# A change to a kernel

A Trainium2 kernel in raw Bass. Each change is traced through the code before it is run; then its result is given, and at the end why.

## The inputs

From the reference program:

~~~python
kernel_name = 'mk_conv_preact_d2_conv_nchw512_r4_e65bf3'
~~~

The reference program's inputs, by name, type and shape:

~~~text
x: float32 [32, 128, 56, 56]
L0_conv_w_offset: float32 [3, 1, 3]
L0_conv_w_deform: float32 [1, 1, 3]
L0_conv_b_deform: float32 [1]
L1_conv_k1_w: float32 [64, 128]
L1_conv_k1_b: float32 [64]
L1_conv_k1_g: float32 [64]
L1_conv_k1_be: float32 [64]
L1_conv_k1_m: float32 [64]
L1_conv_k1_v: float32 [64]
L1_conv_k2_w: float32 [64, 64]
L1_conv_k2_b: float32 [64]
L1_conv_k2_g: float32 [64]
L1_conv_k2_be: float32 [64]
L1_conv_k2_m: float32 [64]
L1_conv_k2_v: float32 [64]
L1_conv_q1_w: float32 [64, 128]
L1_conv_q1_b: float32 [64]
L1_conv_q1_g: float32 [64]
L1_conv_q1_be: float32 [64]
L1_conv_q1_m: float32 [64]
L1_conv_q1_v: float32 [64]
L1_conv_q2_w: float32 [64, 64]
L1_conv_q2_b: float32 [64]
L1_conv_q2_g: float32 [64]
L1_conv_q2_be: float32 [64]
L1_conv_q2_m: float32 [64]
L1_conv_q2_v: float32 [64]
L1_conv_v_w: float32 [64, 128]
L1_conv_v_b: float32 [64]
L1_conv_w_w: float32 [128, 64]
L1_conv_w_b: float32 [128]
~~~

## The kernel

This version passes the check below. Parts that the changes do not touch are left out, as marked.

~~~python
from contextlib import ExitStack
import concourse.bass as bass
from concourse import mybir
F32 = mybir.dt.float32
F32R = mybir.dt.float32r
I32 = mybir.dt.int32
ALU = mybir.AluOpType
ACT = mybir.ActivationFunctionType
AX = mybir.AxisListType
P = 128
NIMG = 32
ROUND = 4
ROUNDS = (NIMG - 4) // ROUND
H = W = 56
HALO = 4
HD = 64
GN = 4
EPS = 1e-5
NEG = -1e30
LN3 = 1.0986122886681098
TAPS = 3
UNITS = 7
STRIPS = 7
SIDE = 8
UPIX = SIDE * SIDE
SPIX = UNITS * UPIX
CHUNKS = 7
BLOCKS = 8
COLUMNS = 7
PROWS = H + 2 * HALO
BPIX = PROWS * SIDE
PAIRS = 4
KEYS = 4 * UPIX
TILES = 25
BATCH = 448
RAWPIX = H * W
RAWS = 4
RING = 5
EPAIRS = (TILES + 1) // 2
ESTRIPS = 4
SCALE, TRANSPOSE, CONTEXT, FINAL = 1, 3, 5, 6
G_SLOT = [-10, -6, -3, 1, 5, 8, 11]
RELU_FIRST = (0, 3)
QUERIES_LATER = (0, 2, 3, 6)
X1_SLOT = [-3, 2, 3, 9, 10, 14, 17]
V_SLOT = [-8, -7, -4, -1, 4, 7, 10]
CH = dict(aggr=12, p1=12, c1=13, d1=14, p3=15, c3=19, d4=20, a4=21, p4=21, d6=25,
          a6=25, d7=26, p7=26, c4=28, d9=28, p11=31, pw=32, c6=36, d13=37)
FIRST_UP = (3, 3, 2)
CH_OF = {0: dict(CH, d6=22), 1: dict(CH, d6=29, a6=29, d7=30, p7=30, c4=31, d9=31, p11=33, pw=34)}
STATS_1 = {4: (0,), 5: (1,), 6: (2,), 8: (3,), 10: (4,), 12: (5, 6)}
STATS = {-3: (0,), 2: (1,), 4: (2,), 6: (3,), 8: (4,), 10: (5,), 11: (6,)}
LOAD = 19
STORE = 13
PIECES = 4
AWAKE = {CH["c3"]: 9, CH["c4"]: 5}
CHAIN_READS = ((2, "d1"), (4, "d4"), (13, "d9"), (15, "d13"))
N_DG, N_PG, N_CG, N_AG = 15, 32, 4, 4
def half_tile(h):
    return divmod(h, UNITS)
def last_tile(s):
    return (UNITS * s + UNITS - 1) // 2
def special(t):
    return t < TILES - 1 and half_tile(2 * t)[0] != half_tile(2 * t + 1)[0]
# ... lines 65 to 78 left out
def outside(t):
    return beyond(2 * t) + ("lower",) + beyond(2 * t + 1)
KINDS = []
# ... lines 82 to 84 left out
class Image:
    def __init__(self, offset, register=None):
        self.offset, self.register = offset, register
    def __add__(self, n):
        return Image(self.offset + n, self.register)
    def exists(self):
        return self.register is not None or 0 <= self.offset < NIMG
    def parity(self):
        return self.offset % 2
    def index(self):
        return self.offset if self.register is None else self.register * ROUND + self.offset
class Event:
    def __init__(self, sem, per, step=1):
        self.sem, self.per, self.step = sem, per, step
        self.before, self.here = 0, 0
    def next(self, n=1):
        self.here += n
        return self.sem
    def count(self, m, k):
        return max(0, m.offset // self.step * self.per + k - self.before)
    def end_part(self, rounds):
        self.before += self.here * rounds
        self.here = 0
def g_slots(m):
    return [at - (FIRST_UP[g] if m.offset == 0 and g < len(FIRST_UP) else 0) for g, at in enumerate(G_SLOT)]
def ch(m):
    return CH_OF.get(m.offset, CH)
def lagged(n, t, lag):
    return (n, t - lag) if t >= lag else (n + -1, t - lag + TILES)
def slots(first, last, drain=0, register=None):
    for o in range(first, last + 1):
        for t in range(TILES):
            yield Image(o, register), t
    for t in range(drain):
        yield Image(last + 1, register), t
def build(nc, x, par, w1, w2, wv, wo, bo, bv, wg, out):
    with ExitStack() as ctx:
        def sb(name, shape, dt=F32):
            return ctx.enter_context(nc.sbuf_tensor(name, shape, dt))
        def sem(name):
            return ctx.enter_context(nc.semaphore(name))
        ident = sb("ident", [P, P])
        ones = sb("ones", [P, P])
        group_avg = sb("group_avg", [P, P])
# ... lines 129 to 140 left out
        within = sb("within", [P, 2, 16])
        cells = sb("cells", [P, 4, KEYS])
        mask = sb("mask", [P, 2, 2, SIDE, SIDE])
        keep = sb("keep", [P, len(KINDS), KEYS])
        par_s = sb("par_s", [P, 2, 5])
        bn_s = sb("bn_s", [P, 2])
# ... lines 147 to 158 left out
        woT = sb("woT", [P, P])
        wvoT = sb("wvoT", [P, P])
        bv_row = sb("bv_row", [P, P])
        wobv = sb("wobv", [P, P])
        raw = sb("raw", [P, RAWS, RAWPIX])
        xb = sb("xb", [P, PAIRS, CHUNKS, 2, UPIX])
        w1x = sb("w1x", [P, 2, P])
        b1x = sb("b1x", [P, 2])
        hid = sb("hid", [P, SPIX])
        qq = sb("qq", [P, TILES, P])
        kk = sb("kk", [P, BLOCKS, BPIX])
        ksp = sb("ksp", [P, 3, 2, 2 * UPIX])
        v = sb("v", [P, STRIPS, CHUNKS, P])
        v_last = sb("v_last", [P, 4, P])
        e = sb("e", [P, RING, KEYS])
        zmin = sb("zmin", [P, RING])
        zs = sb("zs", [P, RING])
        rz = sb("rz", [P, RING])
        eT = sb("eT", [P, ESTRIPS * UNITS * 2 * UPIX])
        stats = sb("stats", [P, UNITS, 6])
        spread_s = sb("spread_s", [P, GN])
        of_x = sb("of_x", [P, 2 + GN])
        of_x1 = sb("of_x1", [P, 2 + GN])
        in_x = sb("in_x", [P, 2 + GN])
        in_x1 = sb("in_x1", [P, 2 + GN])
        squares = sb("squares", [P, GN])
        g1 = sb("g1", [P, 48])
        hats = sb("hats", [P, TAPS, 2, P])
        hat_sum = sb("hat_sum", [P, P])
        diag = sb("diag", [P, P])
        pooled_row = sb("pooled_row", [P, P])
        junk = sb("junk", [P, P])
        ps_s = [ctx.enter_context(nc.psum_tensor(f"ps_s{i}", [P, 512], F32)) for i in range(2)]
        ps_t = [ctx.enter_context(nc.psum_tensor(f"ps_t{i}", [P, 512], F32)) for i in range(2)]
        ps_o = [ctx.enter_context(nc.psum_tensor(f"ps_o{i}", [P, 512], F32)) for i in range(2)]
        ps_p = ctx.enter_context(nc.psum_tensor("ps_p", [P, 512], F32))
        ps_v = ctx.enter_context(nc.psum_tensor("ps_v", [P, 512], F32))
        def strip_of(m, s):
            return raw[:, m.offset % RAWS, :].rearrange(
                "p (r c) -> p r c", c=W)[:, :, SIDE * s:SIDE * (s + 1)]
        in_par, in_w = sem("in_par"), sem("in_w")
        g_const = sem("g_const")
        g_bn = sem("g_bn")
        v_bn = sem("v_bn")
        in_wg = sem("in_wg")
        x_piece = [sem(f"x_piece{i}") for i in range(PIECES - 1)]
        g_zs = sem("g_zs")
        v_mask = sem("v_mask")
        a_zero = sem("a_zero")
        v_zero = sem("v_zero")
        v_w = sem("v_w")
        t_w = sem("t_w")
        t_vo = sem("t_vo")
        v_tab = sem("v_tab")
        a_hats = sem("a_hats")
        g_keep = sem("g_keep")
        N_ID = 2
        N_IOTA = N_ID + 1 + 4
        N_BAND = N_IOTA + 3 + 4
        events = []
        def event(name, per, step=1):
            events.append(Event(sem(name), per, step))
            return events[-1]
        x_in = [event("x_in0", 16, 2), event("x_in1", 16, 2)]
        stored = [event("stored0", 16, 2), event("stored1", 16, 2)]
        s_done = event("s_done", TILES)
        z_done = event("z_done", TILES)
        e_done = event("e_done", TILES)
        rz_done = event("rz_done", TILES)
        n_done = event("n_done", TILES)
        t_done = event("t_done", TILES)
        eT_done = event("eT_done", EPAIRS)
        c_done = event("c_done", TILES)
        o_done = event("o_done", STRIPS)
        h_ps = event("h_ps", STRIPS)
        h_done = event("h_done", STRIPS)
        qk_ps = event("qk_ps", STRIPS)
        q_done = event("q_done", STRIPS)
        k_done = event("k_done", STRIPS)
        k_copied = [event("k_copied0", 16 * 10), event("k_copied1", 16 * 3)]
        v_ps = event("v_ps", COLUMNS)
        v_done = event("v_done", COLUMNS)
        v_copied = event("v_copied", 16 * 10)
        xb_done = event("xb_done", COLUMNS)
        x1_done = event("x1_done", STRIPS)
        bs_done = event("bs_done", UNITS)
        dg, pg, cg, ag = event("dg", N_DG), event("pg", N_PG), event("cg", N_CG), event("ag", N_AG)
        K_COPIES = [1, 1, 3, 1, 3, 1, 3]
        def copies(g):
            return 16 * sum(K_COPIES[i] for i in range(g % 2, g + 1, 2))
        def items_at(n, t):
            for m, rel in ((n, t), (n + 1, t - TILES)):
                if m.exists():
                    yield m, rel
        def chain_at(n, t):
            for m, rel in ((n + 1, t + TILES), (n + 2, t), (n + 3, t - TILES)):
                if m.exists():
                    yield m, rel
        D, SQ, VE, R, T0, ROOT, POS, ZS, EX, RG, SQ1, VE1, R1, BM, M1G = (
            0, 1, 2, 3, 4, 5, 6, 9, 10, 12, 15, 16, 17, 18, 20)
        MEAN, VAR, APART = 0, 1, 2
        X_A, X_B, Y_A, Y_B = 24, 28, 32, 36
        def col(c, n=1):
            return g1[:, c:c + n]
        def moment(a, c, n=1):
            return a[:, c:c + n]
        def images(first, last, drain=0, register=None):
            with nc.Block() as block:
                @block.sync
                def _(sp):
                    sp.dma_start(par_s[:], par.rearrange("p (a b) -> p a b", a=2)).then_inc(in_par, 16)
                    sp.dma_start(wg_s[:], wg.partition_broadcast(P)).then_inc(in_wg, 16)
                    def load(m):
                        sp.wait_ge(stored[m.parity()].sem, stored[m.parity()].count(m + -4, 16))
                        sp.wait_ge(x_in[m.parity()].sem, x_in[m.parity()].count(m + -2, 16))
                        if m.offset == 0:
                            for i in range(PIECES):
                                pixels = slice(2 * BATCH * i, min(2 * BATCH * (i + 1), RAWPIX))
                                sp.dma_start(raw[:, 0, pixels], x[m.index(), :, pixels]).then_inc(
                                    x_piece[i] if i < PIECES - 1 else x_in[0].next(16), 16)
                            return
                        if m.offset == 1:
                            sp.wait_ge(in_w, 7 * 16)
                        sp.dma_start(raw[:, m.offset % RAWS, :],
                                     x[m.index(), :, :]).then_inc(x_in[m.parity()].next(16), 16)
                    def store(m):
                        sp.wait_ge(o_done.sem, o_done.count(m, STRIPS))
                        sp.dma_start(out[m.index(), :, :],
                                     raw[:, m.offset % RAWS, :]
                                     ).then_inc(stored[m.parity()].next(16), 16)
                    def keys(m, g):
                        copied = k_copied[g % 2]
                        sp.wait_ge(k_done.sem, k_done.count(m, g + 1))
                        sp.wait_ge(copied.sem, copied.count(m, copies(g - 2) if g >= 2 else 0))
                        blocks = slice(g, g + 1 if g < STRIPS - 1 else g + 2)
                        sp.dma_start(kk[HD:P, blocks, 0:BPIX - UPIX],
                                     kk[0:HD, blocks, UPIX:BPIX]).then_inc(copied.next(16), 16)
                        if g >= 2 and g % 2 == 0:
                            s = g - 2
                            sp.dma_start(ksp[0:HD, s // 2, :, :],
                                         kk[0:HD, s:s + 2, BPIX - 2 * UPIX:BPIX]).then_inc(copied.next(16), 16)
                            sp.dma_start(ksp[HD:P, s // 2, :, :],
                                         kk[0:HD, s + 1:s + 3, 0:2 * UPIX]).then_inc(copied.next(16), 16)
                    def values(m, s):
                        sp.wait_ge(v_done.sem, v_done.count(m, min(s + 3, COLUMNS)))
                        sp.wait_ge(v_copied.sem, v_copied.count(m, 32 * (s // 2)))
                        sp.dma_start(v[0:HD, s, :, :], v[HD:P, s - 1, :, :]).then_inc(v_copied.next(16), 16)
                        if s < STRIPS - 2:
                            sp.dma_start(v[HD:P, s, :, :], v[0:HD, s + 1, :, :]).then_inc(v_copied.next(16), 16)
                            return
                        for to in (v[HD:P, s, :, :], v[0:HD, s + 1, :, :]):
                            sp.dma_start(to[:, 0:CHUNKS:2, :], v_last[0:HD, :, :]).then_inc(v_copied.next(16), 16)
                            sp.dma_start(to[:, 1:CHUNKS:2, :], v_last[HD:P, 0:CHUNKS // 2, :]
                                         ).then_inc(v_copied.next(16), 16)
                        sp.dma_start(v[HD:P, s + 1, :, :], v[0:HD, 0, :, :]).then_inc(v_copied.next(16), 16)
                    def slot(n, t):
                        if t == (LOAD if n.offset != -1 else 0) and (n + 3).exists():
                            load(n + 3)
                        for m, rel in items_at(n, t):
                            for g, at in enumerate(g_slots(m)):
                                if rel == at + 2:
                                    keys(m, g)
                            for s in (1, 3, 5):
                                if rel == V_SLOT[min(s + 2, COLUMNS - 1)] + 1:
                                    values(m, s)
                        if t == (STORE if n.exists() else FINAL) and (n + -1).exists():
                            store(n + -1)
                    for n, t in slots(first, last, drain, register):
                        slot(n, t)
                    for transfers in x_in + stored + k_copied + [v_copied]:
                        sp.wait_ge(transfers.sem, transfers.here)
                @block.tensor
                def _(pe):
                    def scores(n, t):
                        s, u = half_tile(2 * t)
                        if special(t):
                            pe.wait_ge(k_copied[0].sem, k_copied[0].count(n, copies(s + 2)))
                            pe.wait_ge(q_done.sem, q_done.count(n, s + 2))
                            window = ksp[:, s // 2, :, :]
                        else:
                            if u < 2:
                                g = min(s + 1, STRIPS - 1)
                                pe.wait_ge(k_copied[g % 2].sem, k_copied[g % 2].count(n, copies(g)))
                                pe.wait_ge(k_copied[(g - 1) % 2].sem, k_copied[(g - 1) % 2].count(n, copies(g - 1)))
                                pe.wait_ge(q_done.sem, q_done.count(n, s + 1))
                            window = kk[:, s:s + 2, UPIX * u:UPIX * (u + 2)]
                        i = (TILES * n.parity() + t) % 2
                        pe.wait_ge(z_done.sem, z_done.count(n, t - 1))
                        nc.tensor.matmul(ps_s[i][:, 0:KEYS].rearrange("p (s h k) -> p h s k", s=2, h=2), qq[:, t, :],
                                         window.rearrange("p h (s k) -> p h s k", s=2),
                                         start=True, stop=True).then_inc(s_done.next(), 1)
                    def transposed(n, t):
                        j = t // 2
                        o = ps_t[(EPAIRS * n.parity() + j) % 2]
                        pe.wait_ge(n_done.sem, n_done.count(n, t + 1))
                        if t % 2 == 0:
                            pe.wait_ge(eT_done.sem, eT_done.count(n, j - 1))
                        base = KEYS * (t % 2)
                        for i in range(2):
                            last = nc.tensor.transpose(
                                o[:, base:base + KEYS].rearrange("p (a s k) -> p s a k", a=2, s=2)[:, i],
                                e[:, t % RING, P * i:P * (i + 1)], ident[:])
                        last.then_inc(t_done.next(), 1)
                    def context(n, t):
                        pe.wait_ge(eT_done.sem, eT_done.count(n, t // 2 + 1))
                        for h in (2 * t, 2 * t + 1):
                            s, u = half_tile(h)
                            if s == STRIPS:
                                continue
                            if u == 0:
                                continue
                            if u == 1:
                                pe.wait_ge(o_done.sem, o_done.count(n, s - 1))
                                if s in (0, 2, 4):
                                    pe.wait_ge(v_done.sem, v_done.count(n, s + 2))
                                else:
                                    pe.wait_ge(v_copied.sem, v_copied.count(n, {1: 32, 3: 64, 5: 160, 6: 160}[s]))
                            o = ps_o[(STRIPS * n.parity() + s) % 2]
                            base = 2 * UNITS * (s % ESTRIPS)
                            last = nc.tensor.matmul(o[:, UPIX * (u - 1):UPIX * (u + 1)], v[:, s, u, :],
                                                    eT[:, UPIX * (base + 2 * u - 1):UPIX * (base + 2 * u + 1)],
                                                    start=(u == 1), stop=False, skip_group_check=True)
                            if u == UNITS - 1:
                                rim = eT[:, UPIX * base:UPIX * (base + 2 * UNITS)].rearrange("p (n k) -> p n k", k=UPIX)
                                last = nc.tensor.matmul(
                                    o[:, 0:SPIX].rearrange("p (n k) -> p n k", k=UPIX)[:, 0:UNITS:UNITS - 1, :],
                                    v[:, s, 0, :], rim[:, 0:2 * UNITS:2 * UNITS - 1, :], start=False, stop=True,
                                    skip_group_check=True)
                        last.then_inc(c_done.next(), 1)
                    def hidden(m, g):
                        if g == 0:
                            pe.wait_ge(pg.sem, pg.count(m, 32))
                        pe.wait_ge(q_done.sem, q_done.count(m, g))
                        pe.wait_ge(k_done.sem, k_done.count(m, g))
                        nc.tensor.matmul(ps_p[:, 0:SPIX].rearrange("p (r c) -> p r c", c=SIDE), w1x[:, m.parity(), :],
                                         strip_of(m, g), start=True, stop=True).then_inc(h_ps.next(), 1)
                    def query_and_key(m, g):
                        pe.wait_ge(h_done.sem, h_done.count(m, g + 1))
                        nc.tensor.matmul(ps_p[:, 0:SPIX], w2T[:], hid[:], start=True,
                                         stop=True).then_inc(qk_ps.next(), 1)
                    def values(m, b):
                        i = b // 2
                        pe.wait_ge(v_done.sem, v_done.count(m, b))
                        pe.wait_ge(xb_done.sem, xb_done.count(m, min(2 * i + 2, COLUMNS)))
                        held = [k for k, at in CHAIN_READS if ch(m + 2)[at] <= V_SLOT[b]]
                        if held and (m + 2).exists():
                            pe.wait_ge(dg.sem, dg.count(m + 2, max(held)))
                        if (m + 1).exists():
                            held = [k for k, at in CHAIN_READS if ch(m + 1)[at] <= V_SLOT[b] + TILES]
                            pe.wait_ge(dg.sem, dg.count(m + 1, max(held, default=0)))
                        held = [k for k, at in CHAIN_READS if ch(m)[at] <= V_SLOT[b] + 2 * TILES]
                        pe.wait_ge(dg.sem, dg.count(m, max(held)))
                        for j in range(4 if b % 2 == 0 else CHUNKS - 4):
                            pixels = xb[:, i, 4 * (b % 2) + j, :, :].rearrange("p h k -> p (h k)")
                            last = nc.tensor.matmul(ps_v[:, P * j:P * (j + 1)], pixels,
                                                    wvoT[:], start=True, stop=True)
                        last.then_inc(v_ps.next(), 1)
                    def chain(m, at):
                        if at in (ch(m)["c1"], ch(m)["c3"], ch(m)["c4"], ch(m)["c6"]):
                            banks = sum(v_at <= at - TILES for v_at in V_SLOT)
                            if banks:
                                pe.wait_ge(v_done.sem, v_done.count(m + -1, banks))
                            else:
                                banks = sum(v_at <= at for v_at in V_SLOT)
                                pe.wait_ge(v_done.sem, v_done.count(m + -2, banks))
                        if at == ch(m)["c1"]:
                            pe.wait_ge(g_const, N_BAND)
                            pe.wait_ge(dg.sem, dg.count(m, 1))
                            pe.wait_ge(pg.sem, pg.count(m, 1))
                            nc.tensor.matmul(ps_v[:, 0:2 + GN], group_avg[:], of_x[:], start=True,
                                             stop=True).then_inc(cg.next(), 1)
                        if at == ch(m)["c3"]:
                            pe.wait_ge(pg.sem, pg.count(m, 8))
                            nc.tensor.matmul(ps_v[:, 8:8 + P], ones[:], diag[:], start=True, stop=True).then_inc(cg.next(), 1)
                        if at == ch(m)["c4"]:
                            pe.wait_ge(pg.sem, pg.count(m, 21))
                            nc.tensor.matmul(ps_v[:, 0:2 + GN], group_avg[:], of_x1[:], start=True,
                                             stop=True).then_inc(cg.next(), 1)
                        if at == ch(m)["c6"]:
                            pe.wait_ge(pg.sem, pg.count(m, 31))
                            nc.tensor.matmul(ps_v[:, 0:1], w1T[:], col(Y_B + m.parity()), start=True,
                                             stop=True).then_inc(cg.next(), 1)
                    def tables(t):
                        if t == CH["c1"] + 1:
                            pe.wait_ge(g_const, N_ID)
                            pe.wait_ge(v_w, 3)
                            nc.tensor.transpose(ps_p[:, 0:P], w1_s[:], ident[:])
                            nc.tensor.transpose(ps_p[:, P:2 * P], w2_s[:], ident[:])
                            nc.tensor.transpose(ps_p[:, 2 * P:3 * P], wo_s[:], ident[:]).then_inc(t_w, 1)
                        if t == CH["c1"] + 3:
                            pe.wait_ge(v_tab, 3)
                            pe.wait_ge(dg.sem, dg.count(Image(0), 2))
                            nc.tensor.matmul(ps_v[:, 0:P], wv_s[0:HD, :], woT[0:HD, :], start=True, stop=True)
                            nc.tensor.matmul(ps_v[:, P:2 * P], bv_row[0:HD, :], woT[0:HD, :], start=True,
                                             stop=True).then_inc(t_vo, 1)
                        if t == CH["c3"]:
                            pe.wait_ge(v_tab, 5)
                    def awake(count):
                        for _ in range(count):
                            nc.tensor.matmul(ps_s[0][:, 0:TAPS * P], ident[:], band[:].rearrange("p a b -> p (a b)"),
                                             start=True, stop=True)
                    def slot(n, t):
                        if n.offset == first + 1:
                            tables(t)
                        if n.exists():
                            scores(n, t)
                        m, k = lagged(n, t, TRANSPOSE)
                        if m.exists():
                            transposed(m, k)
                        for m, rel in items_at(n, t):
                            for g, at in enumerate(g_slots(m)):
                                if rel == at:
                                    hidden(m, g)
                            if rel in V_SLOT:
                                values(m, V_SLOT.index(rel))
                        m, k = lagged(n, t, CONTEXT)
                        if m.exists():
                            context(m, k)
                        for m, rel in items_at(n, t):
                            for g, at in enumerate(g_slots(m)):
                                if rel == at + 1:
                                    query_and_key(m, g)
                        for m, at in chain_at(n, t):
                            chain(m, at)
                            if m.offset == 0 and at in AWAKE:
                                awake(AWAKE[at])
                    for n, t in slots(first, last, drain, register):
                        slot(n, t)
                @block.scalar
                def _(act):
                    act.wait_ge(v_zero, 2)
                    for s, d in ((w1_s[:], w1), (w2_s[0:HD, 0:HD], w2[0:HD, :]), (w2_s[HD:P, HD:P], w2[HD:P, :]),
                                 (wo_s[:], wo), (bv_s[:], bv), (wv_s[:], wv), (bo_s[:], bo)):
                        act.dma_start(s, d).then_inc(in_w, 16)
                    for to in (qq[:].rearrange("p a b -> p (a b)"), kk[:].rearrange("p a b -> p (a b)"),
                               xb[:, PAIRS - 1, CHUNKS // 2, 1, :]):
                        nc.scalar.activation(to, zero[:].to_broadcast([P, to.shape[1]]),
                                             ACT.Copy).then_inc(a_zero, 1)
                    act.wait_ge(g_zs, 1)
                    act.wait_ge(a_zero, 2)
                    def exponentials(n, t):
                        i = t % RING
                        act.wait_ge(z_done.sem, z_done.count(n, t + 1))
                        act.wait_ge(rz_done.sem, rz_done.count(n, t + 1 - RING))
                        nc.scalar.activation(e[:, i, :], e[:, i, :], ACT.Exp, bias=zmin[:, i:i + 1], scale=-1.0,
                                             accum_out=zs[:, i:i + 1]).then_inc(e_done.next(), 1)
                    def copy(n, j):
                        last = min(2 * j + 1, TILES - 1)
                        act.wait_ge(t_done.sem, t_done.count(n, last + 1))
                        h = 4 * j
                        s = half_tile(h)[0]
                        if s >= ESTRIPS:
                            act.wait_ge(c_done.sem, c_done.count(n, 2 * j + 2 - ESTRIPS * UNITS // 2))
                        else:
                            act.wait_ge(c_done.sem, c_done.count(n + -1, min(TILES, 2 * j + 2 + ESTRIPS * UNITS // 2)))
                        base = 2 * UPIX * (h % (ESTRIPS * UNITS))
                        size = 4 * 2 * UPIX if last == 2 * j + 1 else 2 * UPIX
                        nc.scalar.activation(eT[:, base:base + size], ps_t[(EPAIRS * n.parity() + j) % 2][:, 0:size],
                                             ACT.Copy).then_inc(eT_done.next(), 1)
                    def hidden(m, g):
                        act.wait_ge(h_ps.sem, h_ps.count(m, g + 1))
                        if g == 0:
                            act.wait_ge(dg.sem, dg.count(m, 15))
                        act.wait_ge(qk_ps.sem, qk_ps.count(m, g))
                        nc.scalar.activation(hid[:], ps_p[:, 0:SPIX], ACT.Relu,
                                             bias=b1x[:, m.parity():m.parity() + 1]).then_inc(h_done.next(), 1)
                    def queries(m, g):
                        act.wait_ge(qk_ps.sem, qk_ps.count(m, g + 1))
                        act.wait_ge(s_done.sem, s_done.count(m + -1, last_tile(g) + 1))
                        src = ps_p[0:HD, 0:SPIX].rearrange("p (u k) -> p u k", k=UPIX)
                        first = UNITS * g // 2
                        for b in range(2):
                            units = range((b + g) % 2, UNITS, 2)
                            at = (UNITS * g + units[0]) // 2
                            last = nc.scalar.activation(
                                qq[HD * b:HD * (b + 1), at:at + len(units), UPIX * b:UPIX * (b + 1)],
                                src[:, units[0]:UNITS:2, :], ACT.Relu, bias=bn_t[0:HD, 1:2])
                        last.then_inc(q_done.next(), 1)
                    def keys(m, g):
                        act.wait_ge(qk_ps.sem, qk_ps.count(m, g + 1))
                        act.wait_ge(s_done.sem, s_done.count(m + -1, last_tile(min(g + 1, STRIPS - 1)) + 1))
                        a = kk[0:HD, g, HALO * SIDE + HALO:HALO * SIDE + HALO + 1]
                        to = bass.AP(a.tensor, a.offset, [list(a.ap[0]), [BPIX - HALO, 2], [SIDE, H], [1, HALO]])
                        src = ps_p[HD:P, 0:SPIX].rearrange("p (r h c) -> p h r c", h=2, c=HALO)
                        nc.scalar.activation(to, src, ACT.Relu, bias=bn_t[HD:P, 1:2]).then_inc(k_done.next(), 1)
                    def slot(n, t):
                        m, k = lagged(n, t, TRANSPOSE)
                        if m.exists() and (k % 2 == 1 or k == TILES - 1):
                            copy(m, k // 2)
                        for m, rel in items_at(n, t):
                            for g in RELU_FIRST:
                                if rel == g_slots(m)[g]:
                                    hidden(m, g)
                        if n.exists():
                            exponentials(n, t)
                        for m, rel in items_at(n, t):
                            for g, at in enumerate(g_slots(m)):
                                if rel == at and g not in RELU_FIRST:
                                    hidden(m, g)
                                if rel == at + 1:
                                    keys(m, g)
                                if rel == at + (2 if g in QUERIES_LATER else 1):
                                    queries(m, g)
                        for m, at in chain_at(n, t):
                            if at == ch(m)["a4"]:
                                act.wait_ge(dg.sem, dg.count(m, 9))
                                act.wait_ge(pg.sem, pg.count((m + -1), 15))
                                for k in range(TAPS):
                                    nc.scalar.activation(hats[:, k, 0, :], iota_f[:], ACT.Abs, bias=col(POS + k),
                                                         scale=-1.0).then_inc(ag.next(), 1)
                                for k in range(TAPS) if m.offset == 0 else ():
                                    act.wait_ge(ag.sem, ag.count(m, k + 1))
                                    nc.scalar.activation(hats[:, k, 1, :], hats[:, k, 0, :], ACT.Relu, bias=ones[:, 0:1],
                                                         scale=-1.0).then_inc(a_hats, 1)
                            if at == ch(m)["a6"]:
                                act.wait_ge(dg.sem, dg.count(m, 10))
                                nc.scalar.activation(col(EX), col(ZS), ACT.Exp, bias=nbd[:, 0:1],
                                                     scale=-1.0).then_inc(ag.next(), 1)
                    for n, t in slots(first, last, drain, register):
                        slot(n, t)
                @block.gpsimd
                def _(gp):
                    n = [0]
                    def done(instruction):
                        n[0] += 1
                        instruction.then_inc(g_const, 1)
                        gp.wait_ge(g_const, n[0])
                    done(gp.memset(ident[:], 0.0))
                    done(gp.affine_select(out=ident[:], in_=ident[:], compare_op=ALU.not_equal, fill=1.0,
                                          base=0, pattern=[[-1, P]], channel_multiplier=1))
                    done(gp.memset(ones[:], 1.0))
                    gp.wait_ge(in_par, 16)
# ... lines 591 to 593 left out
                    gp.tensor_tensor(bn_w[:, 1, :], bn_w[:, 0, :], mhalf[:], ALU.pow).then_inc(g_bn, 1)
                    done(gp.iota(iota_i[:], pattern=[[1, P]], base=0, channel_multiplier=0))
                    done(gp.tensor_copy(iota_f[:], iota_i[:]))
                    done(gp.iota(base_i[:], pattern=[[1, TAPS]], base=-1, channel_multiplier=1))
                    done(gp.tensor_copy(base_f[:], base_i[:]))
                    g3 = group_avg[:].rearrange("p (a b) -> p a b", b=GN)
                    done(gp.memset(group_avg[:], 1.0 / GN))
                    done(gp.affine_select(out=g3, in_=g3, compare_op=ALU.is_ge, fill=0.0, base=0,
                                          pattern=[[-GN, P // GN], [0, GN]], channel_multiplier=1))
                    done(gp.affine_select(out=g3, in_=g3, compare_op=ALU.is_ge, fill=0.0, base=GN - 1,
                                          pattern=[[GN, P // GN], [0, GN]], channel_multiplier=-1))
                    done(gp.memset(band[:], 0.0))
                    for j in range(TAPS):
                        done(gp.affine_select(out=band[:, j, :], in_=band[:, j, :], compare_op=ALU.not_equal,
                                              fill=1.0, base=1 - j, pattern=[[-1, P]], channel_multiplier=1))
                    assert n[0] == N_BAND
                    gp.memset(zs[:], 1.0).then_inc(g_zs, 1)
# ... lines 611 to 625 left out
                    def chain(m, at):
                        def steps(first, *instructions):
                            for i, make in enumerate(instructions):
                                gp.wait_ge(pg.sem, pg.count(m, first + i))
                                make().then_inc(pg.next(), 1)
                        def rsqrt(to, ve, t):
                            return (lambda: gp.tensor_tensor(to, ve, mhalf[:, 0:1], ALU.pow),
                                    lambda: gp.tensor_scalar(t, to, to, ve, ALU.mult, ALU.mult),
                                    lambda: gp.tensor_scalar(t, t, -0.5, 1.5, ALU.mult, ALU.add),
                                    lambda: gp.tensor_tensor(to, to, t, ALU.mult))
                        def variance(to, square, of):
                            return lambda: gp.tensor_scalar(to, square, moment(of, VAR), EPS, ALU.add, ALU.add)
# ... lines 638 to 643 left out
                        if at == ch(m)["p3"]:
                            gp.wait_ge(dg.sem, dg.count(m, 3))
                            steps(1, variance(col(VE), col(SQ), in_x),
                                  lambda: gp.tensor_tensor(col(D), moment(of_x, MEAN), moment(in_x, MEAN), ALU.subtract),
                                  *rsqrt(col(R), col(VE), col(T0)),
                                  lambda: gp.tensor_scalar(diag[:], ident[:], col(D), col(R), ALU.mult, ALU.mult),
                                  lambda: gp.tensor_tensor(col(ROOT), col(VE), col(R), ALU.mult))
                        if at == ch(m)["p4"] and m.offset == 0:
# ... lines 652 to 654 left out
                            def tap(k):
                                far, hat = hats[:, k, 0, :], hats[:, k, 1, :]
                                return (lambda: gp.tensor_scalar(hat, far, -1.0, 1.0, ALU.mult, ALU.add),
                                        lambda: gp.tensor_scalar(hat, hat, 0.0, wg_s[:, 9 + k:10 + k], ALU.max, ALU.mult))
# ... lines 659 to 688 left out
                    def shifted(m, s):
                        gp.wait_ge(h_ps.sem, h_ps.count(m, s + 1))
                        gp.wait_ge(xb_done.sem, xb_done.count(m, min(s + 2, COLUMNS)))
                        to = strip_of(m, s)
                        gp.tensor_scalar(to, to, col(X_A + m.offset % RAWS), col(X_B + m.parity()), ALU.mult,
                                         ALU.add).then_inc(x1_done.next(), 1)
                    def spread(m, b):
                        i, half = divmod(b, 2)
                        if b == 0:
                            gp.wait_ge(pg.sem, pg.count(m, 31))
                            gp.wait_ge(x_in[m.parity()].sem, x_in[m.parity()].count(m, 16))
                            if m.offset == 0:
                                for piece in x_piece:
                                    gp.wait_ge(piece, 16)
                        gp.wait_ge(v_ps.sem, v_ps.count(m + -1, min(2 * i + 2, COLUMNS)))
                        rows = raw[:, m.offset % RAWS, :].rearrange("p (r c) -> p r c", c=W)
                        if b == COLUMNS - 1:
# ... lines 706 to 713 left out
                        for cs, at in parts:
                            for k, rs, src in ((0, slice(0, HALO), rows[:, H - HALO:H, at]),
# ... lines 716 to 718 left out
                                last = gp.tensor_scalar(to[:, k, rs, cs], src, col(Y_A + m.parity()),
                                                        col(Y_B + m.parity()), ALU.mult, ALU.add)
                        last.then_inc(xb_done.next(), 1)
                    def slot(n, t):
                        for m, at in chain_at(n, t):
                            chain(m, at)
                        if n.offset == first + 1 and t == CH["p3"] + 1:
                            borders()
                        for m, rel in items_at(n, t):
                            for b in range(COLUMNS):
                                if rel == V_SLOT[b // 2 * 2] - 6 + b % 2:
                                    spread(m, b)
                            if rel in X1_SLOT:
                                shifted(m, X1_SLOT.index(rel))
# ... lines 733 to 735 left out
                def _(dve):
# ... lines 737 to 741 left out
                    def bn(instruction):
                        made_so_far[0] += 1
                        instruction.then_inc(v_bn, 1)
                        dve.wait_ge(v_bn, made_so_far[0])
# ... lines 746 to 760 left out
                    def made(instruction):
                        mask_steps[0] += 1
                        instruction.then_inc(v_mask, 1)
                        dve.wait_ge(v_mask, mask_steps[0])
# ... lines 765 to 788 left out
                        def cross(k, a, op):
                            for i in range(2):
                                rows = a[:, 0, SIDE * i:SIDE * (i + 1)].unsqueeze(1).unsqueeze(3).to_broadcast(outer)
                                columns = a[:, 1, :].rearrange("p (h c) -> p h c", h=2).unsqueeze(2).to_broadcast(outer)
                                to = cells[:, k, P * i:P * (i + 1)].rearrange("p (h r c) -> p h r c", h=2, r=SIDE)
                                nc.vector.tensor_tensor(to, rows, columns, op).then_inc(v_mask, 1)
                                mask_steps[0] += 1
# ... lines 796 to 799 left out
                    def mask_table():
                        dve.wait_ge(v_mask, mask_steps[0])
                        made(nc.vector.tensor_tensor(cells[:, 1, :], cells[:, 1, :], cells[:, 2, :], ALU.max))
                        made(nc.vector.tensor_tensor(cells[:, 0, :], cells[:, 0, :], cells[:, 1, :], ALU.mult))
                        made(nc.vector.tensor_scalar(cells[:, 0, :], cells[:, 0, :], -NEG, NEG, ALU.mult, ALU.add))
                        made(nc.vector.scalar_tensor_tensor(mask[:].rearrange("p a b c d -> p (a b c d)"),
                                                            cells[:, 3, :], LN3, cells[:, 0, :], ALU.mult, ALU.add))
# ... lines 807 to 836 left out
                    def masked(n, t):
                        i = t % RING
                        dve.wait_ge(s_done.sem, s_done.count(n, t + 1))
                        dve.wait_ge(t_done.sem, t_done.count(n, t + 1 - RING))
                        dve.wait_ge(e_done.sem, e_done.count(n, t + 1 - RING))
                        nc.vector.tensor_tensor_reduce(
                            e[:, i, :], ps_s[(TILES * n.parity() + t) % 2][:, 0:KEYS],
                            mask[:].rearrange("p s h a b -> p (s h a b)"), scale=-1.0, scalar=3e38,
                            op0=ALU.add, op1=ALU.min, accum_out=zmin[:, i:i + 1]).then_inc(z_done.next(), 1)
                    def reciprocals(n, t):
                        i = t % RING
                        dve.wait_ge(e_done.sem, e_done.count(n, t + 1))
                        nc.vector.reciprocal(rz[:, i:i + 1], zs[:, i:i + 1]).then_inc(rz_done.next(), 1)
                    def scaled(n, t):
                        i = t % RING
                        dve.wait_ge(rz_done.sem, rz_done.count(n, t + 1))
                        if outside(t) not in KINDS:
                            nc.vector.tensor_scalar(e[:, i, :], e[:, i, :], rz[:, i:i + 1], None,
                                                    ALU.mult).then_inc(n_done.next(), 1)
                        else:
                            nc.vector.scalar_tensor_tensor(e[:, i, :], e[:, i, :], rz[:, i:i + 1],
                                                           keep[:, KINDS.index(outside(t)), :],
                                                           ALU.mult, ALU.mult).then_inc(n_done.next(), 1)
                    def final(n, s):
                        dve.wait_ge(c_done.sem, c_done.count(n, last_tile(s) + 1))
                        dve.wait_ge(x1_done.sem, x1_done.count(n, s + 1))
                        to = strip_of(n, s)
                        nc.vector.tensor_tensor(
                            to, to, ps_o[(STRIPS * n.parity() + s) % 2][:, 0:SPIX].rearrange("p (r c) -> p r c", c=SIDE),
                            ALU.add).then_inc(o_done.next(), 1)
                    def values(m, b):
                        i = b // 2
                        dve.wait_ge(v_ps.sem, v_ps.count(m, b + 1))
                        if b == 0:
                            dve.wait_ge(v_copied.sem, v_copied.count(m + -1, 160))
                        if b % 2 == 0:
                            dve.wait_ge(c_done.sem, c_done.count(m + -1, last_tile(min(2 * i + 1, STRIPS - 1)) + 1))
                        first, last = 4 * (b % 2), min(CHUNKS, 4 * (b % 2) + 4)
                        to = v[:, 2 * i, first:last, :] if b < COLUMNS - 1 else v_last[:]
                        nc.vector.tensor_tensor(to, ps_v[:, 0:P * (last - first)].rearrange("p (a b) -> p a b", b=P),
                                                wobv[:].unsqueeze(1).to_broadcast([P, last - first, P]),
                                                ALU.add).then_inc(v_done.next(), 1)
                    def chain(m, at):
                        def step(k, instruction):
                            instruction.then_inc(dg.next(), 1)
                            dve.wait_ge(dg.sem, dg.count(m, k))
                        for u in (STATS_1 if m.offset == 1 else STATS).get(at, ()):
                            if u == (2 * (PIECES - 1) if m.offset == 0 else 0):
                                dve.wait_ge(x_in[m.parity()].sem, x_in[m.parity()].count(m, 16))
                            if u == 0:
                                dve.wait_ge(dg.sem, dg.count(m + -1, 1))
# ... lines 888 to 892 left out
                        if at == ch(m)["aggr"]:
                            dve.wait_ge(bs_done.sem, bs_done.count(m, UNITS))
                            dve.wait_ge(dg.sem, dg.count(m, 0))
                            step(1, nc.vector.bn_aggr(moment(of_x, MEAN, 2), stats[:].rearrange("p a b -> p (a b)")))
# ... lines 897 to 912 left out
                        if at == ch(m)["p4"] and m.offset == 0:
# ... lines 914 to 917 left out
                            for k in range(1, TAPS):
                                dve.wait_ge(a_hats, k + 1)
                                dve.wait_ge(pg.sem, pg.count(m, 9 + k))
                                nc.vector.scalar_tensor_tensor(hat_sum[:], hats[:, k, 1, :], wg_s[:, 9 + k:10 + k],
                                                               hat_sum[:], ALU.mult, ALU.add
                                                               ).then_inc(pg.sem, 1 if k < TAPS - 1 else 6)
                        if at == ch(m)["d6"]:
                            dve.wait_ge(pg.sem, pg.count(m, 17))
# ... lines 926 to 943 left out
                    def slot(n, t):
                        if n.offset == first + 1:
                            tables(t)
                        if n.offset == -1 and t == CH["d7"] - TILES + 1:
                            crosses()
                        if n.offset == -1 and t == CH["d13"] - TILES + 2:
                            mask_table()
                        if n.exists():
                            masked(n, t)
                        m, k = lagged(n, t, SCALE)
                        if m.exists():
                            reciprocals(m, k)
                            scaled(m, k)
                        for m, at in chain_at(n, t):
                            chain(m, at)
                        m, k = lagged(n, t, FINAL)
                        if m.exists():
                            for s in range(STRIPS):
                                if k == last_tile(s):
                                    final(m, s)
                        for m, rel in items_at(n, t):
                            if rel in V_SLOT:
                                values(m, V_SLOT.index(rel))
# ... lines 967 to 969 left out
def kernel(**inputs):
# ... lines 971 to 976 left out
    def stacked(top, bottom, layer):
        return _np.stack([_np.concatenate([a[f"{top}{layer}_{p}"], a[f"{bottom}{layer}_{p}"]])
                          for p in ("b", "g", "be", "m", "v")], axis=1)
# ... lines 980 to 992 left out
    args = [nc.dram_tensor(k, t.shape, _mybir.dt.from_np(t.dtype), kind="ExternalInput").ap()
            for k, t in arrays.items()]
    args.append(nc.dram_tensor("out_0_dram", (NIMG, P, H * W), _mybir.dt.float32, kind="ExternalOutput").ap())
# ... lines 996 to 999 left out
~~~

## The check

Each version is built for the chip and then run in the instruction-level simulator with its race detector on. The run must end, and the outputs must be finite and agree with the reference within bounds. A version can fail by a data race, a semaphore race, a deadlock, NaN or inf, wrong values, a read of memory that it has not written, or a refusal by the build. The simulator fills memory that was never written with NaN and refuses most reads of bytes that still belong to an earlier tile. The race detector takes semaphore waits and drains, with what follows from them, as order. Queue order serves between TensorE's matmuls and transposes, except in the row-tile case below; on another engine it does not order a compute instruction's write after an earlier compute instruction's read, whatever the distance. It also counts as data races, when nothing orders them, two engines on one PSUM bank and 32-partition quadrant, reads included; two matmuls from different row tiles of one tiling mode into one bank and quadrant; and two Pool instructions in which different Q7 cores both read or both write the same 16 partitions, the cores being counted from each operand's start partition. A wait on an engine's compute instruction covers its earlier compute instructions. Most reads of SBUF or PSUM bytes last written under another tensor's name are refused, padding included.

## Change 1, to the kernel above

~~~diff
--- before.py
+++ after.py
@@ -227,7 +227,7 @@
         rz_done = event("rz_done", TILES)
         n_done = event("n_done", TILES)
         t_done = event("t_done", TILES)
-        eT_done = event("eT_done", EPAIRS)
+        eT_done = event("eT_done", TILES)
         c_done = event("c_done", TILES)
         o_done = event("o_done", STRIPS)
         h_ps = event("h_ps", STRIPS)
@@ -348,19 +348,14 @@
                                          window.rearrange("p h (s k) -> p h s k", s=2),
                                          start=True, stop=True).then_inc(s_done.next(), 1)
                     def transposed(n, t):
-                        j = t // 2
-                        o = ps_t[(EPAIRS * n.parity() + j) % 2]
+                        o = ps_t[(TILES * n.parity() + t) % 2][:, 0:KEYS].rearrange("p (a s k) -> p s a k", a=2, s=2)
                         pe.wait_ge(n_done.sem, n_done.count(n, t + 1))
-                        if t % 2 == 0:
-                            pe.wait_ge(eT_done.sem, eT_done.count(n, j - 1))
-                        base = KEYS * (t % 2)
+                        pe.wait_ge(eT_done.sem, eT_done.count(n, t - 1))
                         for i in range(2):
-                            last = nc.tensor.transpose(
-                                o[:, base:base + KEYS].rearrange("p (a s k) -> p s a k", a=2, s=2)[:, i],
-                                e[:, t % RING, P * i:P * (i + 1)], ident[:])
+                            last = nc.tensor.transpose(o[:, i], e[:, t % RING, P * i:P * (i + 1)], ident[:])
                         last.then_inc(t_done.next(), 1)
                     def context(n, t):
-                        pe.wait_ge(eT_done.sem, eT_done.count(n, t // 2 + 1))
+                        pe.wait_ge(eT_done.sem, eT_done.count(n, t + 1))
                         for h in (2 * t, 2 * t + 1):
                             s, u = half_tile(h)
                             if s == STRIPS:
@@ -502,18 +497,16 @@
                         act.wait_ge(rz_done.sem, rz_done.count(n, t + 1 - RING))
                         nc.scalar.activation(e[:, i, :], e[:, i, :], ACT.Exp, bias=zmin[:, i:i + 1], scale=-1.0,
                                              accum_out=zs[:, i:i + 1]).then_inc(e_done.next(), 1)
-                    def copy(n, j):
-                        last = min(2 * j + 1, TILES - 1)
-                        act.wait_ge(t_done.sem, t_done.count(n, last + 1))
-                        h = 4 * j
-                        s = half_tile(h)[0]
-                        if s >= ESTRIPS:
-                            act.wait_ge(c_done.sem, c_done.count(n, 2 * j + 2 - ESTRIPS * UNITS // 2))
+                    def copy(n, t):
+                        act.wait_ge(t_done.sem, t_done.count(n, t + 1))
+                        h = 2 * t
+                        if half_tile(h + 1)[0] >= ESTRIPS:
+                            act.wait_ge(c_done.sem, c_done.count(n, t + 1 - ESTRIPS * UNITS // 2))
                         else:
-                            act.wait_ge(c_done.sem, c_done.count(n + -1, min(TILES, 2 * j + 2 + ESTRIPS * UNITS // 2)))
+                            act.wait_ge(c_done.sem, c_done.count(n + -1, min(TILES, t + 1 + ESTRIPS * UNITS // 2)))
                         base = 2 * UPIX * (h % (ESTRIPS * UNITS))
-                        size = 4 * 2 * UPIX if last == 2 * j + 1 else 2 * UPIX
-                        nc.scalar.activation(eT[:, base:base + size], ps_t[(EPAIRS * n.parity() + j) % 2][:, 0:size],
+                        size = 4 * UPIX if t < TILES - 1 else 2 * UPIX
+                        nc.scalar.activation(eT[:, base:base + size], ps_t[(TILES * n.parity() + t) % 2][:, 0:size],
                                              ACT.Copy).then_inc(eT_done.next(), 1)
                     def hidden(m, g):
                         act.wait_ge(h_ps.sem, h_ps.count(m, g + 1))
@@ -543,8 +536,8 @@
                         nc.scalar.activation(to, src, ACT.Relu, bias=bn_t[HD:P, 1:2]).then_inc(k_done.next(), 1)
                     def slot(n, t):
                         m, k = lagged(n, t, TRANSPOSE)
-                        if m.exists() and (k % 2 == 1 or k == TILES - 1):
-                            copy(m, k // 2)
+                        if m.exists():
+                            copy(m, k)
                         for m, rel in items_at(n, t):
                             for g in RELU_FIRST:
                                 if rel == g_slots(m)[g]:
~~~

### Trace

1. The diff, hunk by hunk.
- Hunk 1: `eT_done` counts `TILES` = 25 per image instead of `EPAIRS` = 13.
- Hunk 2, `transposed`: the bank is `ps_t[(TILES * n.parity() + t) % 2]`, columns 0:256 (`KEYS` = 256) only; the wait on `eT_done.count(n, t - 1)` is made on every tile. In `context` the wait becomes `eT_done.count(n, t + 1)`.
- Hunk 3, ScalarE `copy(n, t)`: one tile per call, waits on `t_done` and `c_done`, writes `eT[:, base:base + size]`, reads the same `ps_t` bank.
- Hunk 4, ScalarE `slot`: `copy(m, k)` runs in every slot.

2. Counts of `eT_done`. `count(m, k)` gives `m.offset * per + k - before`, floored at 0. With `lagged(n, t, TRANSPOSE)`, each existing image passes through k = 0..24 once, so `eT_done.next()` fires 25 times per image, matching `per` = 25. Numbering tiles globally as g = 25·offset + t, copy g raises `eT_done` to g + 1. The uses of `eT_done` shown are those in `transposed`, `context` and `copy`, and all three are converted. The call of `images` is left out and is not guessed at.

3. Bank sequence. With 25 odd, `(25 * parity + t) % 2` equals g % 2. Image 0: t=0 bank 0, t=1 bank 1, t=24 bank 0. Image 1: t=0 gives 25 % 2 = 1, t=24 gives 49 % 2 = 1. Image 2: t=0 bank 0. The banks alternate across image borders, and PE and ACT use the same expression.

4. Can a transpose overwrite a bank that is still being copied? Transpose g reuses the bank of g − 2. It waits `eT_done.count(n, t - 1)` = g − 1, which is the value reached when copy g − 2 completes. Image 0, t=0: max(0, −1) = 0, with no earlier user. t=1: 0, first use of bank 1. t=2: 1, copy 0. Image 1, t=0: 24, copy 23 of image 0, which read bank 1. The increment sits on the activation itself; the Trainium skill, "PSUM — Partial Sum Buffer", states that an update attached to the engine instruction fires on its completion.

5. Can the copy read early or collide? `act.wait_ge(t_done.sem, t_done.count(n, t + 1))` waits on the second transpose of tile t, and a wait on an engine's compute instruction covers its earlier compute instructions. While copy g reads its bank, PE may run transpose g + 1 in the other bank; transpose g + 2 is held by step 4. The other matmuls write `ps_s`, `ps_o`, `ps_p` and `ps_v`, each a full 512-column fp32 tensor of its own.

6. Layout. Before, tile t wrote 256 columns at `KEYS * (t % 2)` under `"p (a s k) -> p s a k"`, and pair j landed in `eT` at 128·(4j % 28). Tile t therefore landed at 128·((2t) % 28), since 4j + 2(t % 2) = 2t. Now `base = 2 * UPIX * (h % 28)` with h = 2t is the same address, and the rearrangement inside the 256 columns is the same. k = 256/4 = 64, so each transpose output is [128, 2, 64], 128 columns within one bank. `eT` has 4·7·2·64 = 3584 columns. t=0: 0..256. t=13: 3328..3584, the exact end. t=14: h=28, base 0. t=24: h=48, base 128·20 = 2560, size 128, as the old j=12. Both transposes write all 256 columns before the copy reads 256 or 128 of them.

7. Does `context` read `eT` before it is written? It waits for copy t. Half-tile h = (s, u) occupies columns 64·(base + 2u)..64·(base + 2u + 2), with base = 14·(s % 4). The matmul for u reads blocks base + 2u − 1 and base + 2u, from half-tiles h − 1 and h. The rim matmul at u=6 reads blocks base and base + 13, from u=0 and u=6 of the strip. All have index ≤ 2t + 1, so they come from tiles ≤ t. For t=24, h=48 is (6, 6), and h=49 has s = 7 and is skipped, so only the 128 copied columns and older ones are read.

8. Does the copy overwrite `eT` too early, first branch? `half_tile(2t + 1)[0] >= 4` means 2t + 1 ≥ 28, so t ≥ 14. The region belongs to tile t − 14 of the same image, and the wait `c_done.count(n, t - 13)` covers contexts 0..t − 14. But step 7 shows later readers: the second block of half-tile h is read by the matmul of h + 1, which can be in the next tile, and the first block of u=0 is read by the rim at u=6, three tiles later. So the `c_done` wait alone does not cover them.

9. Is there another chain? Tile t′ = t − 14 has its last readers at context t′ + 3 for even s (s=0: h=0 in tile 0, rim h=6 in tile 3) and also t′ + 3 for odd s (s=1: h=7 in tile 3, h=13 in tile 6). The last reader is at most context t − 11. PE's `slot` issues `transposed` at lag 3 and `context` at lag 5, so before transpose t the queue holds contexts up to t − 3. The copy's wait on `t_done` for transpose t covers earlier TensorE instructions, context t − 11 among them. The Trainium skill, "TensorE: Matmul & The Clock Gate", also states that matmuls finish in program order. For t=14: region 0..256, last read by context 3, issued eight slots before transpose 13. The `t_done` wait closes it.

10. Second branch, t ≤ 13. The wait is `c_done.count(n - 1, min(25, t + 15))`. For t ≤ 10 the region was last written by tile t + 14 of image n − 1; for t = 11..13 by tile t of image n − 1. The tight case is t=10: region 2560.., read by context 24 of n − 1, and the wait is min(25, 25) = 25. For t=0 the region holds tile 14, last read by context 17 of n − 1, while transpose 0 of n follows contexts up to 22 of n − 1 in the queue, so `t_done` covers it. For image 0 the count is max(0, −25 + ≤25) = 0. Against the previous write of the same bytes on ScalarE, the chain is old copy → `eT_done` → context → `t_done` → new copy.

11. Deadlock. With slot number G: transpose g and copy g are both issued in slot g + 3, context g in slot g + 5. Transpose g needs copy g − 2 (slot g + 1) and `n_done` from slot g + 1. Copy g is first in ACT's slot and needs PE's `scores` and `transposed` of that slot. `scores` waits on `z_done` two tiles back and on `q_done` and `k_copied`; odd tiles already had a copy ahead of these producers, and the new even-tile copies add the same dependency. Tested on tile 0: `q_done.count(n, 1)` comes from `queries` at rel −10 + 2, and `copies(1)` from rel −6 + 2, both earlier slots. Special tile 3 needs q_done 2 (rel −5) and keys g=2 (SP, rel −1). Special tile 10 needs q_done 4 (rel 3) and keys g=4 (rel 7). Tile 14 needs keys g=5 (rel 10). Tile 17 needs g=6 (rel 13) and q_done 6 (rel 9). All producers are in earlier slots. The `c_done` values asked for lie at least ten tiles back, and context g needs a copy two slots old, so no cycle forms.

12. Semaphore soundness and legality. `eT_done` has one producer, ScalarE, stepping by 1, so each value names one copy. The copy remains an fp32 `ACT.Copy` from PSUM to SBUF, and no allocation grows.

13. Weighing. Counts, banks and addresses agree, and no wait cycle appears. The riskiest access is the copy's overwrite of `eT`, whose `c_done` wait falls short of the rim readers; `act.wait_ge(t_done.sem, t_done.count(n, t + 1))` closes it. Bank reuse is closed by `eT_done.count(n, t - 1)`. The version is expected to pass.

Verdict before the run: it passes the check (chance of passing: 92 in 100).

### Result

The version passed the check. It also gave the right result on a Trainium2 chip.

## Why change 1 passed

A near version failed with a data race:

~~~text
PsumBankConflict: PSUM bank conflict (core 0): Activation READ(ps_t) and the earlier PE WRITE(ps_t) both use PSUM bank 2, partitions 0-31, and nothing orders them: the earlier instruction is PE instruction #56 and engine Activation is only synchronized with PE instructions through #53.
Prior Instruction I-1725 :  PE Matmult out=[dt.float32@ps_t_set+320:[[512, 128], [128, 2], [1, 64]]] in=[dt.float32@ident_set:[[128, 128], [1, 128]], dt.float32@e_set+384:[[1280, 128], [1, 128]]] start_tensor_calc=True stop_tensor_calc=True is_transpose=True tile_size=(128, 128) tile_position=(0, 0)  update:S[t_done]++1
[cut]
~~~

From that version to this one:

~~~diff
--- before.py
+++ after.py
@@ -190,5 +190,5 @@
         junk = sb("junk", [P, P])
         ps_s = [ctx.enter_context(nc.psum_tensor(f"ps_s{i}", [P, 512], F32)) for i in range(2)]
-        ps_t = ctx.enter_context(nc.psum_tensor("ps_t", [P, 2, KEYS], F32))
+        ps_t = [ctx.enter_context(nc.psum_tensor(f"ps_t{i}", [P, 512], F32)) for i in range(2)]
         ps_o = [ctx.enter_context(nc.psum_tensor(f"ps_o{i}", [P, 512], F32)) for i in range(2)]
         ps_p = ctx.enter_context(nc.psum_tensor("ps_p", [P, 512], F32))
@@ -349,5 +349,5 @@
                                          start=True, stop=True).then_inc(s_done.next(), 1)
                     def transposed(n, t):
-                        o = ps_t[:, (TILES * n.parity() + t) % 2, :].rearrange("p (a s k) -> p s a k", a=2, s=2)
+                        o = ps_t[(TILES * n.parity() + t) % 2][:, 0:KEYS].rearrange("p (a s k) -> p s a k", a=2, s=2)
                         pe.wait_ge(n_done.sem, n_done.count(n, t + 1))
                         pe.wait_ge(eT_done.sem, eT_done.count(n, t - 1))
@@ -507,5 +507,5 @@
                         base = 2 * UPIX * (h % (ESTRIPS * UNITS))
                         size = 4 * UPIX if t < TILES - 1 else 2 * UPIX
-                        nc.scalar.activation(eT[:, base:base + size], ps_t[:, (TILES * n.parity() + t) % 2, 0:size],
+                        nc.scalar.activation(eT[:, base:base + size], ps_t[(TILES * n.parity() + t) % 2][:, 0:size],
                                              ACT.Copy).then_inc(eT_done.next(), 1)
                     def hidden(m, g):
~~~

The rule comes from the Trainium skill, "PSUM — Partial Sum Buffer": two engines may not touch one bank and quadrant at once, even at different columns. With a copy per tile, the copy of tile g waits on `t_done.count(n, t + 1)`, and the transpose of g + 1 waits on `eT_done.count(n, t - 1)`, which is copy g − 1. The two may overlap, so they need different banks.

`ps_t = [... psum_tensor(f"ps_t{i}", [P, 512], F32) ... for i in range(2)]` provides that: each tensor is 2 KiB per partition, one bank, and `(TILES * n.parity() + t) % 2` alternates them. A bank returns at g + 2, whose wait is met by copy g.

The near version declares `ps_t` as `[P, 2, KEYS]`: 2 × 256 fp32 = 2 KiB, both slots in one bank. The message shows the row step 512 and offset 320 = 256 + 64, the second transpose of slot 1. The Activation read in bank 2 is likely the copy of slot 0 from the tile before; it is synchronized through #53, the write is #56. Message and skill page agree.

The kernel before the change also put two tiles in one bank, but its copy waited on `t_done.count(n, last + 1)`, after both.

The trace in hindsight. The forecast was right. Steps 3 to 5 decided it: banks alternate by g % 2, the copy of g overlaps transpose g + 1 only in the other bank, and `eT_done.count(n, t - 1)` holds g + 2.

Step 9 names the wrong transpose in "issued eight slots before transpose 13". The count itself is right, with context 3 in slot 3 + 5 = 8 and transpose 13 in slot 16, but the copy of t=14 waits on transpose 14, in slot 17, nine later. Step 10 is not exact at t=10: tile 24 of image n − 1 wrote only the first 128 columns of that region, and tile 10 of that image wrote the rest. Both conclusions stand.

The pass settles, for the simulated run, the `eT` overwrite of steps 8 to 10 and the cycle question of step 11. Step 2 rested on the left-out call of `images` and on no `eT_done` use in left-out lines.

To carry over. When a PSUM evacuation is regrouped so that the copy of one tile can overlap TensorE's write of the next, add up the bytes per partition of the alternating slots and check that they lie in different 2 KiB banks. Then check that the wait before a bank's reuse covers the copy that last read it.
